# A change to a kernel

A Trainium2 kernel in raw Bass. Each change is traced through the code before it is run; then its result is given, and at the end why.

## The inputs

From the reference program:

~~~python
kernel_name = 'mk_gnn_resnorm_d4_gnn_r32_0c920b'
~~~

The reference program's inputs, by name, type and shape:

~~~text
x: float32 [50000, 128]
src: int32 [25000]
dst: int32 [25000]
edge_type_8: int32 [25000]
edge_weight: float32 [25000]
L0_gnn_p: float32 [128]
L0_gnn_w_ih: float32 [384, 128]
L0_gnn_w_hh: float32 [384, 128]
L0_gnn_b_ih: float32 [384]
L0_gnn_b_hh: float32 [384]
L0_gnn_W0: float32 [128, 128]
L1_gnn_W_pre: float32 [128, 256]
L1_gnn_b_pre: float32 [128]
L1_gnn_W_post: float32 [128, 1664]
L1_gnn_b_post: float32 [128]
L1_gnn_W_lin: float32 [128, 128]
L1_gnn_b_lin: float32 [128]
L2_gnn_Wq: float32 [128, 128]
L2_gnn_bq: float32 [128]
L2_gnn_Wk: float32 [128, 128]
L2_gnn_bk: float32 [128]
L2_gnn_Wv: float32 [128, 128]
L2_gnn_bv: float32 [128]
L2_gnn_Wo: float32 [128, 128]
L2_gnn_bo: float32 [128]
L2_gnn_edge_bias: float32 [8, 8]
L2_gnn_W1: float32 [128, 128]
L2_gnn_b1: float32 [128]
L2_gnn_W2: float32 [128, 128]
L2_gnn_b2: float32 [128]
L2_gnn_g1: float32 [128]
L2_gnn_be1: float32 [128]
L2_gnn_g2: float32 [128]
L2_gnn_be2: float32 [128]
L3_gnn_Wm: float32 [257, 128]
L3_gnn_bm: float32 [128]
L3_gnn_W1: float32 [256, 128]
L3_gnn_b1: float32 [128]
L3_gnn_W2: float32 [128, 128]
L3_gnn_b2: float32 [128]
~~~

## The kernel

This version passes the check below. Parts that the changes do not touch are left out, as marked.

~~~python
from contextlib import ExitStack
import concourse.bass as bass
from concourse import mybir
F32 = mybir.dt.float32
BF16 = mybir.dt.bfloat16
I32 = mybir.dt.int32
U32 = mybir.dt.uint32
ALU = mybir.AluOpType
ACT = mybir.ActivationFunctionType
AX = mybir.AxisListType.X
P = 128
TPG = 4
GROUP = P * TPG
TOP = 128
HEADS = 8
# ... lines 16 to 18 left out
ROOT = float(P) ** -0.5
# ... lines 20 to 40 left out
def tiles(ap):
    return ap.rearrange("p (t f) -> p t f", t=TPG)
# ... lines 43 to 46 left out
def wait(eng, sem, count):
    if not (isinstance(count, int) and count == 0):
        eng.wait_ge(sem, count)
# ... lines 50 to 74 left out
class Mem:
# ... lines 76 to 82 left out
    def sb(self, name, shape, dt=F32):
        return self.nc.alloc_sbuf_tensor(name, shape, dt)
    def ps(self, name):
        return self.nc.alloc_psum_tensor(name, [P, 512], F32)
    def sem(self, name):
        return self.nc.alloc_semaphore(name)
    def sems(self, name, n):
        return [self.sem(f"{name}{k}") for k in range(n)]
class Norm:
    def __init__(self, mem, name, S, per, squares=True, stats=False, by_scalar=False):
        self.per, self.mem = per, mem
# ... lines 94 to 100 left out
        self.var = [mem.sb(f"{name}_var{s}", [P, TPG]) for s in range(S)]
        self.rstd = [mem.sb(f"{name}_rstd{s}", [P, TPG]) for s in range(S)]
        self.summed = mem.sems(name + "_summed", S)
        self.rooted = mem.sems(name + "_rooted", S)
# ... lines 105 to 108 left out
        self.normed = mem.sems(name + "_normed", S)
# ... lines 110 to 114 left out
    def square(self, act, i, s, j, y):
        wait(act, self.summed[s], i * self.per + j)
        act.activation(self.sq[s][:, :, 0:P], y, ACT.Square, scale=ROOT).then_inc(self.squared[s], 1)
    def sums(self, dve, i, s, j):
        wait(dve, self.squared[s], self.nth(i, j))
        dve.tensor_reduce(self.var[s][:], self.sq[s][:], AX, ALU.add).then_inc(self.summed[s], 1)
    def moments(self, dve, i, s, y):
# ... lines 122 to 128 left out
        dve.tensor_scalar(self.var[s][:], self.mv[s][:, :, 1], EPS, None, ALU.add).then_inc(self.summed[s], 1)
    def root(self, pool, i, s, j, minus_half):
        wait(pool, self.summed[s], self.nth(i, j))
        pool.tensor_tensor(self.rstd[s][:], self.var[s][:], minus_half[:], ALU.pow).then_inc(self.rooted[s], 1)
    def root_by_scalar(self, act, i, s, j):
        wait(act, self.summed[s], self.nth(i, j))
        act.activation(self.rstd[s][:], self.var[s][:], ACT.Sqrt).then_inc(self.rooted[s], 1)
    def scale_by_scalar(self, act, i, s, j, out, y):
        wait(act, self.rooted[s], self.nth(i, j))
# ... lines 138 to 140 left out
        ins.then_inc(self.normed[s], 1)
    def wait_for_root(self, dve, i, s, j):
        wait(dve, self.rooted[s], self.nth(i, j))
# ... lines 144 to 153 left out
    def scale(self, dve, i, s, j, out, y):
        self.wait_for_root(dve, i, s, j)
        dve.tensor_tensor(tiles(out), tiles(y), over(self.rstd[s][:], P), ALU.mult).then_inc(self.normed[s], 1)
    def scale_moments(self, dve, i, s, j, out, y):
# ... lines 158 to 162 left out
        ins.then_inc(self.normed[s], 1)
def transpose_tiles(pe, out, rows, ident):
    for t in range(TPG):
        mm = pe.transpose(out[:, t:GROUP:TPG], rows[:, t * P:(t + 1) * P], ident[:])
    return mm
def rows_matmul(pe, out, cols, w, start=False, stop=False):
    for t in range(TPG):
        mm = pe.matmul(out[:, t * P:(t + 1) * P], cols[:, t:GROUP:TPG], w,
                       start=start, stop=stop, skip_group_check=True)
    return mm
def const_rows(pe, out, W, c):
    pe.matmul(out[:], W.ones3[:], W.const[:, c, :, :], start=True, stop=False, skip_group_check=True)
def groups_of(ap):
    return ap.rearrange("(g p t) f -> g p (t f)", p=P, t=TPG)
class Weights:
    def __init__(self, nc):
        mem = Mem(nc)
        square = lambda name: mem.sb("w_" + name, [P, P])
        self.ident = square("ident")
        self.heads = square("heads")
        self.ones = square("ones")
        self.pna_src = square("pna_src")
        self.pna_dense = square("pna_dense")
# ... lines 186 to 194 left out
        self.w1b = square("w1b")
        self.w2_msg = square("w2_msg")
        self.msg_src = square("msg_src")
        self.g2 = square("g2")
        self.be2 = square("be2")
        self.bo = square("bo")
# ... lines 201 to 206 stand in the diff
        self.msg_w = mem.sb("w_msg_w", [1, P])
        self.const = mem.sb("w_const", [3, C_ROWS, TPG, P], BF16)
        self.ones3 = mem.sb("w_ones3", [3, P], BF16)
        self.minus_half = mem.sb("w_minus_half", [P, TPG])
        self.cols = mem.sb("w_cols", [P, 16])
        self.b1_ffn = mem.sb("w_b1_ffn", [P, 1])
        self.b1_msg = mem.sb("w_b1_msg", [P, 1])
# ... lines 214 to 219 stand in the diff
    raw_post = mem.sb("f_post", [P, 13 * P])
    raw = {n: mem.sb("f_" + n, [P, P]) for n in ("linT", "pre", "w1", "w2", "wo", "w1b", "w2m", "wdT")}
    bias8 = mem.sb("f_bias8", [3 * TYPES, HEADS])
    bias_wide = mem.sb("f_bias_wide", [3 * TYPES, P])
    crow = mem.sb("f_crow", [1, C_ROWS * P])
    crow3 = mem.sb("f_crow3", [3, C_ROWS * P])
# ... lines 226 to 230 left out
    tmp = mem.sb("f_tmp", [P, P])
    bank = [mem.ps(f"f_bank{k}") for k in range(8)]
    loaded, made, step = mem.sem("f_loaded"), mem.sem("f_pool_made"), mem.sem("f_vector_step")
    linT_centred, block_made, block_copied = mem.sem("f_linT_centred"), mem.sem("f_block_made"), mem.sem("f_block_copied")
# ... lines 235 to 237 left out
    loads = [
# ... lines 239 to 241 left out
        (W.pna_src[:], A["L1_W_pre_srcT"]), (W.wq[:], A["L2_Wq"]),
# ... lines 243 to 245 left out
        (W.bo[:], A["L2_bo"].to_broadcast([P, P])), (W.cols[:, 0:10], A["columns"]),
    ] + [(rows[0:1, k, :], A["rows"][k:k + 1, :]) for k in range(5)]
    loads += [(bias8[k * TYPES:(k + 1) * TYPES, :], A["L2_edge_bias"]) for k in range(3)] + [(W.split[:], A["split"])]
    cols = W.cols
    with nc.Block() as block:
        @block.sync
        def _(sp):
            for out, src in loads:
                sp.dma_start(out, src).then_inc(loaded, 16)
        @block.gpsimd
        def _(pool):
            heads = W.heads[:].rearrange("p (h d) -> p h d", h=HEADS)
            depth = P // HEADS
            pool.memset(W.ident[:], 1.0).then_inc(made, 1)
            pool.memset(W.heads[:], float(depth) ** -0.5).then_inc(made, 1)
            pool.memset(W.minus_half[:], -0.5).then_inc(made, 1)
            pool.memset(W.ones[:], 1.0).then_inc(made, 1)
            pool.memset(W.ones3[:], 1.0).then_inc(made, 1)
            pool.wait_ge(made, 5)
            pool.affine_select(out=W.ident[:], in_=W.ident[:], compare_op=ALU.is_equal, fill=0.0,
                               base=0, pattern=[[1, P]], channel_multiplier=-1).then_inc(made, 1)
            pool.affine_select(out=heads, in_=heads, compare_op=ALU.is_ge, fill=0.0, base=0,
                               pattern=[[-depth, HEADS], [0, depth]], channel_multiplier=1).then_inc(made, 1)
            pool.wait_ge(made, 7)
            pool.affine_select(out=heads, in_=heads, compare_op=ALU.is_ge, fill=0.0, base=depth - 1,
                               pattern=[[depth, HEADS], [0, depth]], channel_multiplier=-1).then_inc(made, 1)
        @block.vector
        def _(dve):
            steps = [0]
            def then(ins):
                ins.then_inc(step, 1)
                steps[0] += 1
                dve.wait_ge(step, steps[0])
            def centre(out, src):
                mean = sums[0:src.shape[0], :]
                then(dve.tensor_reduce(mean, src, AX, ALU.add))
                then(dve.tensor_scalar(mean, mean, -1.0 / P, None, ALU.mult))
                then(dve.tensor_scalar(out, src, mean, None, ALU.add))
            def constant(c, r):
                then(dve.tensor_copy(crow[:, c * P:(c + 1) * P], r))
            def split(out, x, member):
                n, m = x.shape
                high, middle, low, sum_ = (part3[k][0:n, 0:m] for k in range(4))
# ... lines 289 to 292 left out
                then(dve.tensor_copy(low, x))
                then(dve.tensor_scalar(sum_, high, member[0], None, ALU.mult))
                then(dve.scalar_tensor_tensor(sum_, middle, member[1], sum_, ALU.mult, ALU.add))
                then(dve.scalar_tensor_tensor(sum_, low, member[2], sum_, ALU.mult, ALU.add))
# ... lines 297 to 299 left out
            dve.wait_ge(made, 8)
# ... lines 301 to 310 left out
            then(dve.tensor_scalar(W.g1c[:], W.ident[:], cols[:, G1:G1 + 1], None, ALU.mult))
            centre(W.g1c[:], W.g1c[:])
            then(dve.tensor_scalar(W.w1_ffn[:], raw["w1"][:], cols[:, G1:G1 + 1], None, ALU.mult))
            then(dve.tensor_tensor(row[:], rows[0:1, R_BE1, :], rows[0:1, R_B2_FFN, :], ALU.add))
            centre(row[:], row[:])
            constant(C_FFN, row[:])
            centre(row[:], rows[0:1, R_B2_MSG, :])
            constant(C_MSG, row[:])
            then(dve.tensor_copy(bias_wide[:].rearrange("p (h d) -> p h d", h=HEADS), over(bias8[:], P // HEADS)))
# ... lines 320 to 329 stand in the diff
                dve.wait_ge(own_made, k + 1)
                then(dve.tensor_copy(W.own[:, k, :], bank[4][:, 0:P]))
                then(dve.tensor_copy(row[:], bank[5][0:1, 0:P]))
                if k == 0:
                    centre(rows[0:1, R_B_LIN, :], rows[0:1, R_B_LIN, :])
                    then(dve.tensor_tensor(rows[0:1, R_B_LIN, :], rows[0:1, R_B_LIN, :], bank[5][0:1, P:2 * P], ALU.add))
# ... lines 336 to 346 stand in the diff
            constant(C_PNA_DENSE, row[:])
            dve.tensor_tensor(W.b1_ffn[:], cols[:, B1_FFN:B1_FFN + 1], bank[7][:, 0:1], ALU.add)
            dve.tensor_tensor(W.b1_msg[:], cols[:, B1_MSG:B1_MSG + 1], bank[7][:, 1:2], ALU.add)
            dve.tensor_tensor(W.w1a_edge[:], W.w1a[:], bank[7][:, P:2 * P], ALU.add).then_inc(rows_done, 1)
            dve.wait_ge(thrice_made, 1)
            then(dve.tensor_copy(crow3[:, 0:GROUP], bank[0][0:3, :]))
            then(dve.tensor_copy(crow3[:, GROUP:], bank[1][0:3, 0:C_ROWS * P - GROUP]))
            split(W.const[:], crow3[:], [W.ident[0:3, k:k + 1] for k in range(3)])
        @block.tensor
        def _(pe):
            pe.wait_ge(loaded, 16 * len(loads))
            pe.wait_ge(made, 8)
            pe.wait_ge(linT_centred, 1)
            for b in range(13):
                if b >= 4:
                    pe.wait_ge(block_copied, b - 3)
                pe.matmul(bank[b % 4][:, 0:P], raw_post[:, b * P:(b + 1) * P], raw["linT"][:],
                          start=True, stop=True).then_inc(block_made, 1)
            pe.matmul(bank[5][0:1, P:2 * P], cols[:, B_POST:B_POST + 1], raw["linT"][:], start=True, stop=True)
            for k in range(3):
                pe.wait_ge(csum_made, k + 1)
                pe.matmul(bank[5][0:1, 0:P], cols[:, B_PRE:B_PRE + 1], csum[:], start=True, stop=True)
                pe.matmul(bank[4][:, 0:P], raw["pre"][:], csum[:], start=True, stop=True).then_inc(own_made, 1)
            pe.wait_ge(std_made, 1)
            pe.matmul(bank[6][0:1, 0:P], W.ones[:, 0:1], tmp[:], start=True, stop=True)
            pe.matmul(bank[7][:, 0:1], raw["w1"][:], cols[:, BE1:BE1 + 1], start=True, stop=True)
            pe.matmul(bank[7][:, 1:2], raw["w1b"][:], cols[:, BM:BM + 1], start=True, stop=True)
# ... lines 374 to 377 left out
class EdgeData:
    def __init__(self, nc, plan):
        mem = Mem(nc)
        self.src0 = mem.sb("e_src0", [P, plan.LT], I32)
        self.src = mem.sb("e_src", [P, plan.LT], I32)
# ... lines 383 to 387 left out
        self.amp = mem.sb("e_amp", [P, plan.ET])
        self.att = mem.sb("e_att", [P, plan.ET])
    def add_low(self, nc, plan):
        self.low = Mem(nc).sb("e_low", [P, plan.EP], BF16)
    def add_keep(self, nc, plan):
        self.keep = Mem(nc).sb("e_keep", [P, plan.EP], BF16)
class OwnRows:
    def __init__(self, nc, plan):
        mem = Mem(nc)
        self.own = mem.sb("o_own", [P, plan.ET, 2])
        self.deg = mem.sb("o_deg", [P, plan.ET])
        self.half = mem.sb("o_half", [P, plan.ET])
    def root(self, mem, pool, Ed):
        rooted = mem.sem("o_rooted")
        pool.tensor_tensor(Ed.dinv[:], self.deg[:], self.half[:], ALU.pow).then_inc(rooted, 1)
        pool.wait_ge(rooted, 1)
        pool.tensor_copy(self.own[:, :, 1], Ed.dinv[:]).then_inc(rooted, 1)
        pool.wait_ge(rooted, 2)
    def scatter(self, mem, pool, D, Ed, plan, first, last):
        slot = [mem.sb(f"o_slot{u}_{first}", [P, TPG], I32) for u in range(2)]
        send = [mem.sb(f"o_send{u}_{first}", [P, TPG, 2]) for u in range(2)]
        slotted, moved = mem.sems(f"o_slotted_{first}_", 2), mem.sems(f"o_moved_{first}_", 2)
        def one_round(i):
            for u in range(2):
                at = bass.ds((i * 2 + u + first) * TPG, TPG)
                wait(pool, moved[u], i * 16 * TPG)
                pool.tensor_copy(slot[u][:], Ed.out[:, at]).then_inc(slotted[u], 1)
                pool.tensor_copy(send[u][:], self.own[:, at, :]).then_inc(slotted[u], 1)
# ... lines 416 to 428 left out
class Lookup:
    def __init__(self, mem, name, node, table, n):
        self.mem, self.node, self.table, self.n = mem, node, table, n
# ... lines 432 to 441 left out
    def take(self, pool, i, first, row, factor=None):
        at = bass.ds(first, self.n)
# ... lines 444 to 447 left out
def scan_rows(nc, A, D, W, plan):
    EG = plan.AG
    mem = Mem(nc)
    dst, prev = mem.sb("r_dst", [EG, GROUP], I32), mem.sb("r_prev", [EG, GROUP], I32)
    wt = mem.sb("r_wt", [EG, GROUP])
    keep, low = mem.sb("r_keep", [EG, GROUP], BF16), mem.sb("r_low", [EG, GROUP], BF16)
    ones, zeros = mem.sb("r_ones", [EG, GROUP]), mem.sb("r_zeros", [EG, GROUP])
    whole = mem.sb("r_whole", [EG, GROUP])
    part = [mem.sb(f"r_part{k}", [EG, GROUP]) for k in range(2)]
# ... lines 457 to 460 left out
    turned, back = mem.ps("r_turned"), mem.ps("r_back")
    loaded, step, stored = mem.sem("r_loaded"), mem.sem("r_vector_step"), mem.sem("r_stored")
    ends, lined, carried, entered, full = (mem.sem("r_" + n) for n in ("ends", "lined", "carried", "entered", "full"))
    with nc.Block() as block:
# ... lines 465 to 479 left out
            def then(ins):
                ins.then_inc(step, 1)
                steps[0] += 1
                dve.wait_ge(step, steps[0])
# ... lines 484 to 503 left out
        def _(pe):
            pe.wait_ge(ends, 1)
            last = slice(GROUP - 1, GROUP)
            for k, rows in enumerate((part[0], part[1], whole)):
                mm = pe.transpose(turned[0:1, k * P:k * P + EG], rows[:, last], W.ident[0:EG, 0:EG])
            mm.then_inc(lined, 1)
            pe.wait_ge(carried, 1)
            for k in range(2):
                mm = pe.matmul(back[0:EG, k:k + 1], carry[0:1, k, 0:EG], W.ones[0:1, 0:1], start=True, stop=True)
            mm.then_inc(entered, 1)
def edge_tables(nc, A, D, W, Ed, Own, plan):
    C, ET, EG = plan.C, plan.ET, plan.AG
    mem = Mem(nc)
    nxt = mem.sb("t_next", [P, ET], I32)
    dsti = mem.sb("t_dst", [P, ET], I32)
    cnt, end = mem.sb("t_cnt", [P, ET]), mem.sb("t_end", [P, ET])
    pos = mem.sb("t_pos", [P, ET], I32)
    base_i = mem.sb("t_base_i", [P, C], I32)
    base = mem.sb("t_base", [P, C, 2])
    loaded, step, stored = mem.sem("t_loaded"), mem.sem("t_vector_step"), mem.sem("t_stored")
    made, logged, tables = mem.sem("t_pool_made"), mem.sem("t_logged"), mem.sem("t_tables")
    NONE = float(1 << 22)
    LOADS = 7
    with nc.Block() as block:
        @block.sync
        def _(sp):
            tok = lambda ap: ap.rearrange("g (p t) -> p g t", t=TPG)
# ... lines 531 to 543 left out
            def then(ins):
                ins.then_inc(step, 1)
                steps[0] += 1
                dve.wait_ge(step, steps[0])
# ... lines 548 to 572 left out
def scores(nc, A, D, W, Ed, Own, plan, score):
    C, LAST = plan.C, plan.LAST
    mem = Mem(nc)
# ... lines 576 to 581 left out
    loaded, used = mem.sems("s_loaded", BUFS), mem.sem("s_used")
# ... lines 583 to 585 left out
    with nc.Block() as block:
        @block.sync
        def _(sp):
            sp.dma_start(pb[:], A["L0_p"].to_broadcast([P, P])).then_inc(p_loaded, 16)
            for n, (a, b, parts) in enumerate(chunks):
                if n >= BUFS:
                    sp.wait_ge(used, n - BUFS + 1)
                for lo, hi in pieces(parts):
                    src = bass.AP(tensor=A["x"].tensor, offset=(lo * C + a) * P,
# ... lines 595 to 613 left out
def top_nodes(nc, A, D, W, Ed, Own, plan, score, weight):
    C, LEVELS = plan.C, 3
    mem = Mem(nc)
# ... lines 617 to 635 left out
    step, loaded, made = mem.sem("k_step"), mem.sem("k_loaded"), mem.sem("k_made")
    best_found, best_stored, lists_loaded, val_loaded = (
        mem.sem("k_" + n) for n in ("best_found", "best_stored", "lists_loaded", "val_loaded"))
    found, rooted, tanhed = mem.sem("k_found"), mem.sem("k_rooted"), mem.sem("k_tanhed")
    normed, weighted, turned, copied, gates, opened, inner, newed = (
# ... lines 641 to 705 left out
            def then(ins):
                ins.then_inc(step, 1)
                steps[0] += 1
                dve.wait_ge(step, steps[0])
# ... lines 710 to 747 left out
class FeedForward:
    TURN, COPY, HIDDEN, GELU, PRODUCT, SQUARE, SUM, SCALE, JOIN, MOMENTS, LAST, STEPS = range(12)
    def __init__(self, mem, name, S, W, norm, j, last, jl, bank_wide, bank_rows, n, nT, h, y3, x, out):
        self.n, self.nT, self.h, self.y3, self.x, self.out = n, nT, h, y3, x, out
        self.S, self.W, self.norm, self.j, self.last, self.jl = S, W, norm, j, last, jl
        self.bw, self.br = bank_wide, bank_rows
        self.turned, self.copied, self.hidden, self.gelued, self.rows_made, self.joined, self.added = (
            mem.sems(name + "_" + n, S)
            for n in ("turned", "copied", "hidden", "gelued", "rows_made", "joined", "added"))
    def pe(self, pe, k, s, i):
        W = self.W
# ... lines 759 to 803 left out
def dense_pass(nc, A, D, W, Ed, plan):
    S, N, DG = plan.DS, plan.N, plan.DG
    mem = Mem(nc)
# ... lines 807 to 810 left out
    norm = Norm(mem, "dn", S, 5)
# ... lines 812 to 816 left out
    loaded, turned, copied, rows_made, residual, hidden, relued, st1, st2, st3, st4, biased = (sem[n] for n in names)
# ... lines 818 to 823 left out
    FF = SCALE2 + 1
    TURN3 = FF + ff.STEPS
    COPY3, HIDDEN, RELU, PRODUCT, RESIDUAL, SQUARE4, SUM4, SCALE4, STEPS = range(TURN3 + 1, TURN3 + 10)
    LAG = (0, 6, 17, 23)
    look = Lookup(mem, "dk", Ed.src0, D["node_row"], plan.LOOKUPS)
    look_at = [1 + q * (STEPS - 3) // plan.LOOKUPS for q in range(plan.LOOKUPS)]
    def part(ap, g):
        parts = P
        if isinstance(g, int) and g >= plan.NF:
            parts = max(0, (N - g * GROUP) // TPG)
        return bass.AP(tensor=ap.tensor, offset=g * GROUP * P, ap=[[TPG * P, parts], [1, TPG * P]]), parts
    with nc.Block() as block:
        @block.sync
        def _(sp):
            t1, t2, t3 = (groups_of(D[f"x{k}"]) for k in (1, 2, 3))
            def load(s, g):
                src, parts = part(A["x"], g)
                if parts == 0:
                    src, parts = part(A["x"], 0)
# ... lines 843 to 976 left out
        self.index, self.table, self.rows, self.mem = index, table, rows, mem
# ... lines 978 to 995 left out
def tok(ap, g):
    return over(ap[:, bass.ds(g * TPG, TPG)], P)
def pos(ap, g):
    return ap[:, bass.ds(g * GROUP, GROUP)]
def gcn_edges(nc, A, D, W, Ed, plan):
    S, rounds = plan.ES, plan.EG // plan.ES
    mem = Mem(nc)
    rows = lambda n: [mem.sb(f"g_{n}{s}", [P, GROUP]) for s in range(S)]
    src, own, x0, scaled, ownd, run, u, y, x1 = (rows(n) for n in ("src", "own", "x0", "scaled", "ownd", "run", "u", "y", "x1"))
    bank_src, bank_own, bank_out = ([mem.ps(f"g_{n}{s}") for s in range(S)] for n in ("bsrc", "bown", "bout"))
# ... lines 1006 to 1008 left out
    copied, weighted, turned, scanned, summed, made, mixed, masked, stored = (
# ... lines 1010 to 1012 left out
    WEIGH, TURN, SCAN, SUM, PRODUCT, OUTER, ADD, MOMENTS, SCALE, STEPS = range(10)
    AHEAD = TURN
    LAG = (0, 4)
    with nc.Block() as block:
        @block.gpsimd
        def _(pool):
# ... lines 1019 to 1021 left out
            def step(k, s, i):
                if another(i, rounds):
# ... lines 1024 to 1026 left out
                    if k == AHEAD + TPG:
                        wait(pool, copied[s], i + 1)
# ... lines 1029 to 1034 left out
        def _(act):
            def step(k, s, i):
                if k == WEIGH:
                    gown.arrived(act, i, s)
                    wait(act, mixed[s], 2 * i)
                    act.copy(x0[s][:], own[s][:]).then_inc(copied[s], 1)
# ... lines 1041 to 1044 left out
        def _(dve):
            dve.memset(run[S - 1][:], 0.0).then_inc(began, 1)
            dve.wait_ge(began, 1)
            def step(k, s, i):
                g = i * S + s
                if k == WEIGH:
                    gsrc.arrived(dve, i, s)
                    dve.tensor_tensor(tiles(scaled[s][:]), tiles(src[s][:]), tok(Ed.coef, g), ALU.mult).then_inc(weighted[s], 1)
                    gown.arrived(dve, i, s)
                    dve.tensor_tensor(tiles(ownd[s][:]), tiles(own[s][:]), tok(Ed.dinv, g), ALU.mult).then_inc(weighted[s], 1)
                if k == SCAN:
                    wait(dve, masked[s], 32 * i + 32)
                    wait(dve, turned[s], i + 1)
                    wait(dve, scanned[s - 1], i + 1 if s else i)
                    dve.tensor_tensor_scan(run[s][:], pos(Ed.keep, g), bank_src[s][:], run[s - 1][:, GROUP - 1:GROUP],
                                           ALU.mult, ALU.add).then_inc(scanned[s], 1)
                if k == SUM:
                    wait(dve, scanned[s], i + 1)
                    dve.tensor_tensor(u[s][:], run[s][:], bank_own[s][:], ALU.add).then_inc(summed[s], 1)
                if k == OUTER:
                    wait(dve, made[s], i + 1)
                    dve.tensor_tensor(tiles(y[s][:]), tiles(bank_out[s][:]), tok(Ed.dinv, g), ALU.mult).then_inc(mixed[s], 1)
                if k == ADD:
                    wait(dve, mixed[s], 2 * i + 1)
                    wait(dve, copied[s], i + 1)
                    dve.tensor_tensor(y[s][:], y[s][:], x0[s][:], ALU.add).then_inc(mixed[s], 1)
                if k == MOMENTS:
                    wait(dve, mixed[s], 2 * i + 2)
                    last.moments(dve, i, s, y[s])
                if k == SCALE:
                    wait(dve, stored[s], 16 * i)
                    last.scale_moments(dve, i, s, 0, x1[s], y[s])
            in_turns(dve, rounds, LAG, STEPS, step)
        @block.tensor
        def _(pe):
            def step(k, s, i):
                if k == TURN:
                    wait(pe, weighted[s], 2 * i + 2)
                    wait(pe, summed[s], i)
                    transpose_tiles(pe, bank_src[s], scaled[s], W.ident)
                    transpose_tiles(pe, bank_own[s], ownd[s], W.ident).then_inc(turned[s], 1)
                if k == PRODUCT:
                    wait(pe, summed[s], i + 1)
                    wait(pe, mixed[s], 2 * i)
                    rows_matmul(pe, bank_out[s], u[s], W.gru[:], start=True, stop=True).then_inc(made[s], 1)
            in_turns(pe, rounds, LAG, STEPS, step)
        @block.sync
        def _(sp):
            def step(k, s, i):
                g = i * S + s
                if k == WEIGH:
                    for mask, row in ((Ed.keep, D["keep"]), (Ed.low, D["low"])):
                        sp.dma_start(pos(mask, g), row[bass.ds(g, 1), :].to_broadcast([P, GROUP])).then_inc(masked[s], 16)
                if k == SCALE:
                    wait(sp, last.normed[s], i + 1)
                    sp.dma_start(table[g + plan.DG], x1[s][:]).then_inc(stored[s], 16)
            in_turns(sp, rounds, LAG, STEPS, step)
            if plan.AG > plan.EG:
                for g in range(plan.EG, plan.AG):
                    sp.dma_start(pos(Ed.low, g), D["low"][g:g + 1, :].to_broadcast([P, GROUP])).then_inc(padded, 16)
                sp.wait_ge(padded, 16 * (plan.AG - plan.EG))
            for s in range(S):
                sp.wait_ge(stored[s], 16 * rounds)
def pna_edges(nc, A, D, W, Ed, plan):
    S, rounds = plan.ES, plan.EG // plan.ES
    mem = Mem(nc)
    rows = lambda n: [mem.sb(f"p_{n}{s}", [P, GROUP]) for s in range(S)]
# ... lines 1112 to 1134 stand in the diff
            def load_own(s, i):
                sp.dma_start(own[s][:], tin[i * S + s + plan.DG]).then_inc(loaded[s], 16)
            def load_counts(s, i):
                sp.dma_start(rc[s][:], D["rcount"][bass.ds(i * S + s, 1), :].to_broadcast([P, GROUP])).then_inc(counted[s], 16)
            for s in range(S):
                load_own(s, 0)
                load_counts(s, 0)
            def step(k, s, i):
                if k == COPY and another(i, rounds):
                    wait(sp, turned[s], 2 * i + 2)
                    load_own(s, i + 1)
                if k == SUBTRACT and another(i, rounds):
                    wait(sp, averaged[s], 2 * i + 2)
                    load_counts(s, i + 1)
                if k == SCALE:
                    wait(sp, norm.normed[s], i + 1)
                    sp.dma_start(tout[i * S + s + plan.DG], x2[s][:]).then_inc(stored[s], 16)
            in_turns(sp, rounds, LAG, STEPS, step, tail=1)
            for s in range(S):
                sp.wait_ge(stored[s], 16 * rounds)
        @block.gpsimd
        def _(pool):
            if plan.AG > plan.EG:
                pool.memset(Ed.dst[:, plan.EG * TPG:], 0)
# ... lines 1159 to 1164 stand in the diff
                        gsrc.begin(pool, i + 1, s, (i + 1) * S + s)
                    gsrc.tile(pool, s, AHEAD.index(k))
                if k in LOOK:
                    if k == LOOK[0]:
                        look[s].begin(pool, i, (i * S + s) * TPG, 2)
                    look[s].fetch(pool, LOOK.index(k))
                if k == SUM:
                    norm.root(pool, i, s, 0, W.minus_half)
                    look[s].take(pool, i, (i * S + s) * TPG, Ed.dst)
# ... lines 1174 to 1229 stand in the diff
        def _(dve):
            norm.set_eps(dve, began)
            for k, rows_ in enumerate((mx, mn, s1, s2)):
                dve.memset(rows_[S - 1][:], 0.0).then_inc(began, 1)
            dve.wait_ge(began, S + 4)
            end = slice(GROUP - 1, GROUP)
# ... lines 1236 to 1250 stand in the diff
                    dve.tensor_tensor(var[s][:], s2[s][:], rc[s][:], ALU.mult).then_inc(averaged[s], 1)
                if k == SUBTRACT:
                    wait(dve, averaged[s], 2 * i + 2)
                    wait(dve, m2_made[s], i + 1)
                    dve.tensor_tensor(var[s][:], var[s][:], m2[s][:], ALU.subtract).then_inc(var_made[s], 1)
# ... lines 1256 to 1275 stand in the diff
def attention_edges(nc, A, D, W, Ed, plan):
    S, rounds = plan.AS, plan.A_ROUNDS
    mem = Mem(nc)
    rows = lambda n: [mem.sb(f"a_{n}{s}", [P, GROUP]) for s in range(S)]
    src, own, srcT, ownT, q, qk = (rows(n) for n in ("src", "own", "srcT", "ownT", "q", "qk"))
    fade, prob, pv, den, acc, x2b = (rows(n) for n in ("fade", "prob", "pv", "den", "acc", "x2b"))
# ... lines 1282 to 1285 left out
    v = srcT
    wide, sums = [mem.ps(f"a_wide{s}") for s in range(S)], [mem.ps(f"a_sums{s}") for s in range(S)]
    norm = Norm(mem, "an", S, 2)
    last = Norm(Mem(nc), "al", S, 1, squares=False, stats=True)
    ff = FeedForward(mem, "af", S, W, norm, 0, last, 0, wide, sums,
                     n=prob, nT=srcT, h=ownT, y3=fade, x=x2b, out=x3)
    gsrc = Gather(mem, "as", S, Ed.src, D["x2"], src)
    gown = Gather(mem, "ao", S, Ed.dst, D["x2"], own)
    (turned, copied, q_made, q_moved, k_made, v_made, v_moved, matched, hot_made, logits, peaked, differed, exped, valued,
     scanned, divided, out_made, residual, loaded, stored) = (mem.sems("a_" + n, S) for n in (
        "turned", "copied", "q_made", "q_moved", "k_made", "v_made", "v_moved", "matched", "hot_made", "logits", "peaked", "differed",
        "exped", "valued", "scanned", "divided", "out_made", "residual", "loaded", "stored"))
    wide_inv, widened = qk, mem.sems("a_widened", S)
    den_turned, inverted, spread = mem.sems("a_den_turned", S), mem.sems("a_inverted", S), mem.sems("a_spread", S)
# ... lines 1300 to 1302 left out
    BQc, BKc, BVc = (W.cols[:, k:k + 1] for k in (BQ, BK, BV))
    (TURN, COPY, PROJECT, MOVE, MATCH, LOGITS, PEAK, DIFFER, FADE, EXP, ACCUMULATE, VALUES, INVERT, WIDEN, SPREAD,
     DIVIDE, PRODUCT, RESIDUAL, SQUARE, SUM, SCALE, FF) = range(22)
    STEPS = FF + ff.STEPS
    AHEAD_SRC, AHEAD_OWN = range(PROJECT, PROJECT + 3 * TPG, 3), range(SPREAD + 1, SPREAD + 1 + 3 * TPG, 3)
    LAG = (0, 8, 14)
    with nc.Block() as block:
        @block.sync
        def _(sp):
            def load(s, i):
                sp.dma_start(typ[s][:], A["type_row"][bass.ds(i * S + s, 1), :].to_broadcast([3 * TYPES, GROUP])).then_inc(loaded[s], 16)
            for s in range(S):
                load(s, 0)
            def step(k, s, i):
# ... lines 1317 to 1319 left out
                if k == FF + ff.LAST:
                    wait(sp, last.normed[s], i + 1)
                    sp.dma_start(tout[i * S + s + plan.DG], x3[s][:]).then_inc(stored[s], 16)
            in_turns(sp, rounds, LAG, STEPS, step, tail=1)
            for s in range(S):
                sp.wait_ge(stored[s], 16 * rounds)
        @block.gpsimd
        def _(pool):
# ... lines 1328 to 1330 left out
            def step(k, s, i):
# ... lines 1332 to 1338 left out
                if k == COPY:
                    gown.arrived(pool, i, s)
                    wait(pool, ff.joined[s], i)
                    pool.tensor_tensor(tiles(x2b[s][:]), tiles(own[s][:]), each(W.be2[:], TPG), ALU.add).then_inc(ff.added[s], 1)
# ... lines 1343 to 1347 left out
        def _(pe):
            def step(k, s, i):
                if k == TURN:
                    gsrc.arrived(pe, i, s)
                    wait(pe, norm.normed[s], 2 * i)
                    transpose_tiles(pe, wide[s], src[s], W.ident).then_inc(turned[s], 1)
                    gown.arrived(pe, i, s)
                    transpose_tiles(pe, sums[s], own[s], W.ident).then_inc(turned[s], 1)
                if k == PROJECT:
                    wait(pe, copied[s], 2 * i + 2)
                    pe.matmul(sums[s][:], W.wq[:], ownT[s][:], start=True, stop=True).then_inc(q_made[s], 1)
# ... lines 1359 to 1367 left out
                if k == VALUES:
                    wait(pe, scanned[s], 2 * i + 1)
                    for t in range(TPG):
                        mm = pe.matmul(wide[s][:, t * HEADS:(t + 1) * HEADS], den[s][:, t:GROUP:TPG], W.ident[:, 0:P:P // HEADS],
                                       start=True, stop=True)
                    mm.then_inc(den_turned[s], 1)
                if k == SPREAD:
                    wait(pe, widened[s], i + 1)
                    for t in range(TPG):
                        mm = pe.transpose(wide[s][:, t:GROUP:TPG], wide_inv[s][:, t * P:(t + 1) * P], W.ident[:])
# ... lines 1378 to 1412 left out
        def _(dve):
# ... lines 1414 to 1418 left out
            end = slice(GROUP - 1, GROUP)
# ... lines 1420 to 1472 left out
def message_edges(nc, A, D, W, Ed, plan):
    S, rounds = plan.ES, plan.EG // plan.ES
    mem = Mem(nc)
    rows = lambda n: [mem.sb(f"m_{n}{s}", [P, GROUP]) for s in range(S)]
    src, own, srcT, ownT, mx, h, y, x4 = (rows(n) for n in ("src", "own", "srcT", "ownT", "mx", "h", "y", "x4"))
    wrow = [mem.sb(f"m_wrow{s}", [1, GROUP]) for s in range(S)]
    oslot = [mem.sb(f"m_oslot{s}", [P, TPG], I32) for s in range(S)]
    bank = [[mem.ps(f"m_b{s}{k}") for k in range(4)] for s in range(S)]
    norm = Norm(mem, "mn", S, 1, by_scalar=True)
    gsrc = Gather(mem, "mg", S, Ed.src, D["x3"], src)
    turned, copied, made, scanned, hidden, relued, out_made, residual, loaded, oslotted, stored = (
# ... lines 1484 to 1487 left out
    TURN, COPY, SOURCE, OWN, HIDDEN, RELU, PRODUCT, RESIDUAL, SQUARE, SUM, SCALE, SCATTER = range(12)
    STEPS = SCATTER + TPG
    AHEAD = range(COPY, COPY + 2 * TPG, 2)
    LAG = (0, 7)
# ... lines 1492 to 1593 left out
def build(nc, A, out, nodes, edges):
    plan = Plan(nodes, edges)
    EG, AG, R = plan.EG, plan.AG, plan.R
# ... lines 1597 to 1607 left out
    W = Weights(nc)
    with nc.cleanup_on_exit():
        fold_weights(nc, A, W)
    Ed = EdgeData(nc, plan)
# ... lines 1612 to 1614 left out
        mem = Mem(nc)
# ... lines 1616 to 1675 left out
def kernel(**inputs):
# ... lines 1677 to 1682 left out
    for name, v in arrays.items():
        fed["in_" + name] = v
        A[name] = nc.dram_tensor("in_" + name, v.shape, mybir.dt.from_np(v.dtype), kind="ExternalInput").ap()
# ... lines 1686 to 1689 left out
~~~

## The check

Each version is built for the chip and then run in the instruction-level simulator with its race detector on. The run must end, and the outputs must be finite and agree with the reference within bounds. A version can fail by a data race, a semaphore race, a deadlock, NaN or inf, wrong values, a read of memory that it has not written, or a refusal by the build. The simulator fills memory that was never written with NaN and refuses most reads of bytes that still belong to an earlier tile.

## Change 1, to the kernel above

~~~diff
--- before.py
+++ after.py
@@ -201,6 +201,7 @@
         self.gru = square("gru")
         self.gru_dense = square("gru_dense")
         self.post = mem.sb("w_post", [P, 13, P])
+        self.post_x = self.post[:, X_BLOCK, :]
         self.own = mem.sb("w_own", [P, 3, P])
         self.head_bias = mem.sb("w_head_bias", [3 * TYPES, P], BF16)
         self.split = mem.sb("w_split", [3 * TYPES, 4])
@@ -214,6 +215,11 @@
 G1, BE1, B1_FFN, BQ, BK, BV, B1_MSG, BM, B_POST, B_PRE = range(10)
 C_FFN, C_MSG, C_WO, C_PNA_DENSE, C_PNA = range(5)
 C_ROWS = C_PNA + 3
+STATS, SCALERS = 4, 3
+MX, MN, MEAN, STD = range(STATS)
+X_BLOCK = STATS * SCALERS
+def stat_block(n, k):
+    return n * SCALERS + k
 R_BE1, R_B2_FFN, R_B2_MSG, R_B_LIN, R_BO, R_MADE = range(6)
 def fold_weights(nc, A, W):
     mem = Mem(nc)
@@ -320,10 +326,11 @@
             split(W.head_bias[:], bias_wide[:], [W.split[:, k + 1:k + 2] for k in range(3)])
             for b in range(13):
                 dve.wait_ge(block_made, b + 1)
-                dve.tensor_copy(W.post[:, b, :], bank[b % 4][:, 0:P]).then_inc(block_copied, 1)
+                to = X_BLOCK if b == 0 else stat_block((b - 1) % STATS, (b - 1) // STATS)
+                dve.tensor_copy(W.post[:, to, :], bank[b % 4][:, 0:P]).then_inc(block_copied, 1)
             dve.wait_ge(block_copied, 13)
             for k in range(3):
-                mx, mn, mean = (W.post[:, 1 + 4 * k + n, :] for n in range(3))
+                mx, mn, mean = (W.post[:, stat_block(n, k), :] for n in (MX, MN, MEAN))
                 then(dve.tensor_tensor(csum[:], mx, mn, ALU.add))
                 dve.tensor_tensor(csum[:], csum[:], mean, ALU.add).then_inc(csum_made, 1)
                 then(dve.tensor_scalar(mn, mn, -1.0, None, ALU.mult))
@@ -336,11 +343,11 @@
                     then(dve.tensor_tensor(row[:], row[:], rows[0:1, R_B_LIN, :], ALU.add))
                 constant(C_PNA + k, row[:])
             then(dve.tensor_scalar(tmp[:], W.ident[:], -1.0 / P, None, ALU.add))
-            then(dve.tensor_tensor(W.pna_dense[:], W.post[:, 0, :], tmp[:], ALU.add))
+            then(dve.tensor_tensor(W.pna_dense[:], W.post_x, tmp[:], ALU.add))
             then(dve.tensor_tensor(W.own[:, 0, :], W.own[:, 0, :], W.pna_dense[:], ALU.add))
             ln2 = 0.6931471805599453
-            then(dve.scalar_tensor_tensor(tmp[:], W.post[:, 8, :], ln2, W.post[:, 4, :], ALU.mult, ALU.add))
-            then(dve.scalar_tensor_tensor(tmp[:], W.post[:, 12, :], 1.0 / ln2, tmp[:], ALU.mult, ALU.add))
+            then(dve.scalar_tensor_tensor(tmp[:], W.post[:, stat_block(STD, 1), :], ln2, W.post[:, stat_block(STD, 0), :], ALU.mult, ALU.add))
+            then(dve.scalar_tensor_tensor(tmp[:], W.post[:, stat_block(STD, 2), :], 1.0 / ln2, tmp[:], ALU.mult, ALU.add))
             dve.tensor_scalar(tmp[:], tmp[:], EPS ** 0.5, None, ALU.mult).then_inc(std_made, 1)
             dve.wait_ge(last_made, 1)
             then(dve.tensor_tensor(row[:], rows[0:1, R_B_LIN, :], bank[6][0:1, 0:P], ALU.add))
@@ -1112,23 +1119,31 @@
     src, own, srcT, ownT, neg, sqr, rc = (rows(n) for n in ("src", "own", "srcT", "ownT", "neg", "sqr", "rc"))
     mx, mn, s1, s2, mean, var = (rows(n) for n in ("mx", "mn", "s1", "s2", "mean", "var"))
     y, x2 = (rows(n) for n in ("y", "x2"))
-    m2, std, ya = sqr, var, neg
-    bank = [[mem.ps(f"p_b{s}{k}") for k in range(4)] for s in range(S)]
+    m2, std = sqr, var
+    amp, att = ([mem.sb(f"p_{n}{s}", [P, TPG]) for s in range(S)] for n in ("amp", "att"))
+    bank_src, bank_own = ([mem.ps(f"p_{n}{s}") for s in range(S)] for n in ("bsrc", "bown"))
+    bank_out = [mem.ps(f"p_bout{t}") for t in range(TPG)]
+    part = lambda t, k: bank_out[t][:, k * P:(k + 1) * P]
     norm = Norm(mem, "pn", S, 1)
     gsrc = Gather(mem, "pg", S, Ed.src, D["x1"], src)
     look = [Lookup(mem, f"pk{s}", Ed.dst0, D["node_row"], TPG) for s in range(S)]
-    (turned, copied, made, negated, squared, scanned, averaged, m2_made, var_made, rooted, mixed,
+    (turned, copied, made, negated, squared, scanned, averaged, m2_made, var_made, rooted, scalers,
      loaded, stored) = (mem.sems("p_" + n, S) for n in (
         "turned", "copied", "made", "negated", "squared", "scanned", "averaged", "m2_made", "var_made", "rooted",
-        "mixed", "loaded", "stored"))
-    sums_made, counted = mem.sems("p_sums_made", S), mem.sems("p_counted", S)
+        "scalers", "loaded", "stored"))
+    tile_made, plain, amped, mixed = (mem.sems("p_" + n, S) for n in ("tile_made", "plain", "amped", "mixed"))
+    counted = mem.sems("p_counted", S)
     began = mem.sem("p_began")
     tin, tout = groups_of(D["x1"]), groups_of(D["x2"])
-    TURN = 0
-    (COPY, SOURCE, OWN, SCAN, MEAN, EXTREMES, SUBTRACT, CLAMP, ROOT, DEVIATION, SCALERS, ADD, ADD2, SQUARE, SUM,
-     SCALE, STEPS) = range(TURN + 1, TURN + 18)
-    AHEAD, LOOK = (COPY, SOURCE, SCAN, EXTREMES), (OWN, MEAN, SUBTRACT, CLAMP)
-    LAG = (0, 6)
+    TURN, COPY, SOURCE, SCAN, MEAN_, SUBTRACT, CLAMP, ROOT = range(8)
+    PRODUCT = 12
+    PRODUCTS = (PRODUCT, PRODUCT + 2, PRODUCT + 3, PRODUCT + 4)
+    MIX = (PRODUCT + 1, PRODUCT + 3, PRODUCT + 5, PRODUCT + 6)
+    SQUARE, SUM, SCALE, STEPS = range(PRODUCT + 7, PRODUCT + 11)
+    STEPS = 2 * (PRODUCT - 1)
+    AHEAD, LOOK = (COPY, SOURCE, SCAN, MEAN_), (SUBTRACT, CLAMP, ROOT, ROOT + 1)
+    LAG = (0, PRODUCT - 1)
+    assert SCALE < STEPS
     with nc.Block() as block:
         @block.sync
         def _(sp):
@@ -1159,6 +1174,11 @@
             for s in range(S):
                 gsrc.fetch(pool, 0, s, s)
             def step(k, s, i):
+                if k == TURN:
+                    at = bass.ds((i * S + s) * TPG, TPG)
+                    wait(pool, mixed[s], TPG * i)
+                    pool.tensor_copy(amp[s][:], Ed.amp[:, at]).then_inc(scalers[s], 1)
+                    pool.tensor_copy(att[s][:], Ed.att[:, at]).then_inc(scalers[s], 1)
                 if k in AHEAD and another(i, rounds):
                     if k == AHEAD[0]:
                         wait(pool, turned[s], 2 * i + 1)
@@ -1174,56 +1194,63 @@
             in_turns(pool, rounds, LAG, STEPS, step, tail=1)
         @block.tensor
         def _(pe):
-            def products(s, n, cols, stop=False):
-                for k in range(3):
-                    mm = rows_matmul(pe, bank[s][1 + k], cols[s], W.post[:, 1 + 4 * k + n, :], stop=stop)
-                return mm
+            def products(s, i, t):
+                out = bank_out[t][:, 0:SCALERS * P]
+                at = slice(t, GROUP, TPG)
+                if s:
+                    wait(pe, mixed[0], TPG * i + t + 1)
+                elif not (isinstance(i, int) and i == 0):
+                    pe.wait_ge(mixed[S - 1], TPG * i - TPG + t + 1)
+                pe.matmul(out, W.ones3[:], W.const[:, C_PNA:C_PNA + SCALERS, 0, :], start=True, stop=False, skip_group_check=True)
+                pe.matmul(out, ownT[s][:, at], W.own[:], start=False, stop=False, skip_group_check=True)
+                for n, cols in ((MX, mx), (MN, mn), (MEAN, mean), (STD, std)):
+                    mm = pe.matmul(out, cols[s][:, at], W.post[:, stat_block(n, 0):stat_block(n, SCALERS), :],
+                                   start=False, stop=n == STD, skip_group_check=True)
+                mm.then_inc(tile_made[s], 1)
             def step(k, s, i):
                 if k == TURN:
                     gsrc.arrived(pe, i, s)
-                    wait(pe, mixed[s], 4 * i)
-                    transpose_tiles(pe, bank[s][0], src[s], W.ident).then_inc(turned[s], 1)
+                    wait(pe, scanned[s], 4 * i)
+                    transpose_tiles(pe, bank_src[s], src[s], W.ident).then_inc(turned[s], 1)
                     wait(pe, loaded[s], 16 * i + 16)
-                    transpose_tiles(pe, bank[s][1], own[s], W.ident).then_inc(turned[s], 1)
+                    transpose_tiles(pe, bank_own[s], own[s], W.ident).then_inc(turned[s], 1)
                 if k == SOURCE:
                     wait(pe, copied[s], 2 * i + 1)
-                    pe.matmul(bank[s][0][:], W.pna_src[:], srcT[s][:], start=True, stop=True).then_inc(made[s], 1)
-                if k == OWN:
-                    wait(pe, copied[s], 2 * i + 2)
-                    for b in range(3):
-                        const_rows(pe, bank[s][1 + b], W, C_PNA + b)
-                        rows_matmul(pe, bank[s][1 + b], ownT[s], W.own[:, b, :])
-                if k == EXTREMES:
-                    wait(pe, scanned[s], 4 * i + 4)
-                    products(s, 0, mx)
-                    products(s, 1, mn)
-                if k == SUBTRACT:
-                    wait(pe, averaged[s], 2 * i + 1)
-                    products(s, 2, mean)
-                if k == DEVIATION:
-                    wait(pe, rooted[s], i + 1)
-                    products(s, 3, std, stop=True).then_inc(sums_made[s], 1)
+                    pe.matmul(bank_src[s][:], W.pna_src[:], srcT[s][:], start=True, stop=True).then_inc(made[s], 1)
+                if k in PRODUCTS:
+                    if k == PRODUCT:
+                        wait(pe, copied[s], 2 * i + 2)
+                        wait(pe, scanned[s], 4 * i + 4)
+                        wait(pe, averaged[s], 2 * i + 1)
+                        wait(pe, rooted[s], i + 1)
+                    products(s, i, PRODUCTS.index(k))
             in_turns(pe, rounds, LAG, STEPS, step)
         @block.scalar
         def _(act):
             def step(k, s, i):
                 if k == COPY:
                     wait(act, turned[s], 2 * i + 1)
-                    act.copy(srcT[s][:], bank[s][0][:]).then_inc(copied[s], 1)
+                    act.copy(srcT[s][:], bank_src[s][:]).then_inc(copied[s], 1)
                     wait(act, turned[s], 2 * i + 2)
-                    act.copy(ownT[s][:], bank[s][1][:]).then_inc(copied[s], 1)
-                if k == OWN:
+                    act.copy(ownT[s][:], bank_own[s][:]).then_inc(copied[s], 1)
+                if k == SCAN:
                     wait(act, made[s], i + 1)
-                    act.activation(sqr[s][:], bank[s][0][:], ACT.Square).then_inc(squared[s], 1)
-                    act.activation(neg[s][:], bank[s][0][:], ACT.Copy, scale=-1.0).then_inc(negated[s], 1)
-                if k == EXTREMES:
+                    act.activation(neg[s][:], bank_src[s][:], ACT.Copy, scale=-1.0).then_inc(negated[s], 1)
+                    act.activation(sqr[s][:], bank_src[s][:], ACT.Square).then_inc(squared[s], 1)
+                if k == MEAN_:
                     wait(act, averaged[s], 2 * i + 1)
                     act.activation(m2[s][:], mean[s][:], ACT.Square).then_inc(m2_made[s], 1)
                 if k == ROOT:
                     wait(act, var_made[s], 2 * i + 2)
                     act.activation(std[s][:], var[s][:], ACT.Sqrt).then_inc(rooted[s], 1)
+                if k in MIX:
+                    t = MIX.index(k)
+                    if t == 0:
+                        wait(act, norm.normed[s], i)
+                    wait(act, tile_made[s], TPG * i + t + 1)
+                    act.copy(y[s][:, t * P:(t + 1) * P], part(t, 0)).then_inc(plain[s], 1)
                 if k == SQUARE:
-                    wait(act, mixed[s], 4 * i + 4)
+                    wait(act, mixed[s], TPG * i + TPG)
                     norm.square(act, i, s, 0, tiles(y[s][:]))
             in_turns(act, rounds, LAG, STEPS, step)
         @block.vector
@@ -1236,15 +1263,15 @@
             def step(k, s, i):
                 g = i * S + s
                 if k == SCAN:
-                    wait(dve, made[s], i + 1)
+                    wait(dve, scanned[s - 1], 4 * (i + 1 if s else i))
+                    wait(dve, tile_made[s], TPG * i)
+                    wait(dve, negated[s], i + 1)
+                    dve.tensor_tensor_scan(mn[s][:], pos(Ed.low, g), neg[s][:], mn[s - 1][:, end], ALU.add, ALU.max).then_inc(scanned[s], 1)
                     wait(dve, squared[s], i + 1)
-                    wait(dve, negated[s], i + 1)
-                    wait(dve, scanned[s - 1], 4 * (i + 1 if s else i))
-                    dve.tensor_tensor_scan(s1[s][:], pos(Ed.keep, g), bank[s][0][:], s1[s - 1][:, end], ALU.mult, ALU.add).then_inc(scanned[s], 1)
-                    dve.tensor_tensor_scan(mx[s][:], pos(Ed.low, g), bank[s][0][:], mx[s - 1][:, end], ALU.add, ALU.max).then_inc(scanned[s], 1)
                     dve.tensor_tensor_scan(s2[s][:], pos(Ed.keep, g), sqr[s][:], s2[s - 1][:, end], ALU.mult, ALU.add).then_inc(scanned[s], 1)
-                    dve.tensor_tensor_scan(mn[s][:], pos(Ed.low, g), neg[s][:], mn[s - 1][:, end], ALU.add, ALU.max).then_inc(scanned[s], 1)
-                if k == MEAN:
+                    dve.tensor_tensor_scan(s1[s][:], pos(Ed.keep, g), bank_src[s][:], s1[s - 1][:, end], ALU.mult, ALU.add).then_inc(scanned[s], 1)
+                    dve.tensor_tensor_scan(mx[s][:], pos(Ed.low, g), bank_src[s][:], mx[s - 1][:, end], ALU.add, ALU.max).then_inc(scanned[s], 1)
+                if k == MEAN_:
                     wait(dve, counted[s], 16 * i + 16)
                     wait(dve, scanned[s], 4 * i + 4)
                     dve.tensor_tensor(mean[s][:], s1[s][:], rc[s][:], ALU.mult).then_inc(averaged[s], 1)
@@ -1256,20 +1283,19 @@
                 if k == CLAMP:
                     wait(dve, var_made[s], 2 * i + 1)
                     dve.tensor_scalar(var[s][:], var[s][:], 0.0, EPS, ALU.max, ALU.add).then_inc(var_made[s], 1)
-                if k == SCALERS:
-                    wait(dve, sums_made[s], i + 1)
-                    dve.tensor_tensor(tiles(ya[s][:]), tiles(bank[s][2][:]), tok(Ed.amp, g), ALU.mult).then_inc(mixed[s], 1)
-                    dve.tensor_tensor(tiles(y[s][:]), tiles(bank[s][3][:]), tok(Ed.att, g), ALU.mult).then_inc(mixed[s], 1)
-                if k == ADD:
-                    wait(dve, mixed[s], 4 * i + 2)
-                    dve.tensor_tensor(ya[s][:], ya[s][:], bank[s][1][:], ALU.add).then_inc(mixed[s], 1)
-                if k == ADD2:
-                    wait(dve, mixed[s], 4 * i + 3)
-                    dve.tensor_tensor(y[s][:], y[s][:], ya[s][:], ALU.add).then_inc(mixed[s], 1)
+                if k in MIX:
+                    t = MIX.index(k)
+                    c = slice(t * P, (t + 1) * P)
+                    if t == 0:
+                        wait(dve, scalers[s], 2 * i + 2)
+                    wait(dve, plain[s], TPG * i + t + 1)
+                    dve.scalar_tensor_tensor(y[s][:, c], part(t, 1), amp[s][:, t:t + 1], y[s][:, c], ALU.mult, ALU.add).then_inc(amped[s], 1)
+                    wait(dve, amped[s], TPG * i + t + 1)
+                    dve.scalar_tensor_tensor(y[s][:, c], part(t, 2), att[s][:, t:t + 1], y[s][:, c], ALU.mult, ALU.add).then_inc(mixed[s], 1)
                 if k == SUM:
                     norm.sums(dve, i, s, 0)
                 if k == SCALE:
-                    wait(dve, mixed[s], 4 * i + 4)
+                    wait(dve, mixed[s], TPG * i + TPG)
                     wait(dve, stored[s], 16 * i)
                     norm.scale(dve, i, s, 0, x2[s][:], y[s][:])
             in_turns(dve, rounds, LAG, STEPS, step)
~~~

### Trace

1. Hunks in order.
- `Weights`: view `post_x` = block 12 of `W.post`.
- Constants `STATS`, `SCALERS` = 4, 3; `MX..STD`; `X_BLOCK` = 12; `stat_block` = 3n + k.
- `fold_weights`: copies into `W.post` permuted; readers renamed.
- `pna_edges` memory: `ya` dropped; `amp`, `att` [128, 4]; PSUM `bank_src`, `bank_own` per slot, four shared `bank_out`; semaphores `scalers`, `tile_made`, `plain`, `amped`; new step numbers, `LAG = (0, 11)`.
- Pool: copies of `amp`, `att` at TURN.
- PE: `products` per tile, 384 columns; new waits.
- Act: negate before square, new MIX copy.
- DVE: scans reordered, MIX replaces SCALERS/ADD/ADD2.

2. Permutation. Old b = 1 + 4k + n, so n = (b−1) % 4, k = (b−1) // 4. b=1 → 0, b=2 → 3, b=5 → 1, b=12 → 11, b=0 → 12: a bijection. Old blocks 4, 8, 12 are STD with k = 0, 1, 2, as rewritten. `stat_block(n, 0):stat_block(n, 3)` is 3n:3n+3, the three scalers in order; STD gives 9:12, short of block 12. The module name `MEAN` = 2 is not shadowed, since the step is now `MEAN_`. Both `range` unpackings match: 8 names, and 4 names for 19..22.

3. Schedule. `LAG` has two entries, so S = 2. PRODUCTS = 12, 14, 15, 16; MIX = 13, 15, 17, 18; SQUARE 19, SUM 20, SCALE 21; STEPS 22; LOOK = 5..8. `in_turns` is left out. By its arguments slot 1 runs 11 steps behind: slot 0 at step k pairs with slot 1 at k−11, or at k+11 of the previous round.

4. Space and operands. PSUM: 2 + 2 + 4 = 8 banks, as before. Each product writes 384 fp32 ≤ 512 into one bank. Moving operands: `W.const[:, 4:7, 0, :]` is [3, 3, 128] bf16 against bf16 `ones3`; `W.own[:]` is [128, 3, 128] fp32. The later dims step within the partition row. The old `const_rows` added all four t-slices across the bank; `W.const[:]` is filled from `crow3` of width C_ROWS·128, which has no t axis. The broadcasting write in `split` is left out. `scalar_tensor_tensor` takes one PSUM input, one SBUF input and an SBUF pointer scalar, all from partition 0. The first matmul has `start=True` on all 128 partitions, and each bank holds one group.

5. Values. y = part0 + amp·part1 + att·part2, matching old bank 1 + amp·bank 2 + att·bank 3. Tile t uses `cols[:, t:GROUP:TPG]`, as `rows_matmul` did, and lands at `y[:, t*P:(t+1)*P]` with `amp[s][:, t]` = `Ed.amp[:, g*TPG + t]`.

6. Shared `bank_out[t]`. Can PE overwrite it before the other slot has mixed it? Slot 1, i=0, t=0 waits `mixed[0]` ≥ 1; t=3 waits ≥ 4. Slot 0, i=1, t=0 waits `mixed[1]` ≥ 4−4+1 = 1; i=2, t=2 waits ≥ 7. DVE increments `mixed` once per tile, on its last read. The first read is covered by `wait(dve, amped[s], ...)`, and Act's read by `wait(dve, plain[s], ...)`. Act and DVE never share the bank at once because of that `plain` wait and PE's waits on `mixed`. Closed.

7. `bank_src[s]`. Writers: TURN transposes, SOURCE matmul. TURN of round i waits `scanned[s]` ≥ 4i, after both PSUM scans of round i−1; those sit behind `negated` and `squared`, so Act's reads are finished as well. SOURCE waits `copied[s]` ≥ 2i+1. In SCAN the `mn` scan reads SBUF only; `wait(dve, squared[s], i + 1)` precedes the two scans that read `bank_src`, so Act and DVE do not meet there. The dropped `made` wait is carried by Act's `wait(act, made[s], i + 1)` through `negated`.

8. `bank_own[s]`. The old guard `wait(pe, mixed[s], 4 * i)` is gone. The round i−1 reader is the `ownT` copy; PE waited `copied[s]` ≥ 2(i−1)+2 at PRODUCT of round i−1, earlier in its own stream. That closes it.

9. `ownT[s]`, `srcT[s]` overwrite at COPY of round i. Is PE finished with round i−1's reads? Act's own MIX t=3 of round i−1 waited `tile_made[s]` ≥ 4i, and its SCAN waited `made[s]` ≥ i. Both precede COPY in Act's stream. `tile_made` sits on the last matmul; the Trainium skill, "TensorE: Matmul & The Clock Gate", states that matmuls complete in program order.

10. `mx`, `mn`, `mean`, `var`/`std`. `wait(dve, tile_made[s], TPG * i)` precedes the scans, MEAN_ and SUBTRACT, so PE's reads are over. The carry read of `mx[s-1]` is covered by `wait(dve, scanned[s - 1], ...)`, which also orders the overwrite after the other slot's carry read. PE's reads at PRODUCT wait `scanned` 4i+4, `averaged` 2i+1, `rooted` i+1.

11. `neg`, `sqr`/`m2`. Act writes them at SCAN after `made` ≥ i+1, behind TURN's `scanned` ≥ 4i: prior scans done. The remaining prior reader is SUBTRACT reading `m2`; Act's ROOT of round i−1 waited `var_made` ≥ 2i. The `m2` write waits `averaged` 2i+1, issued after `scanned` 4i+4, so the `s2` scan has read `sqr`. The `mean` overwrite follows `m2_made` waited in round i−1.

12. `y[s]`. Act's copy at t=0 waits `norm.normed[s]` ≥ i, so the scale of round i−1 has read it. Act's own square of round i−1 is ordered through squared → summed → rooted → normed. DVE's chain per tile is plain → amped → mixed; SQUARE and SCALE wait 4i+4.

13. `amp`, `att`. Pool writes after `mixed[s]` ≥ 4i, behind all reads of round i−1. DVE waits `scalers[s]` ≥ 2i+2, the full count; round i+1's increments need `mixed` ≥ 4i+4, so no other increment can meet the wait. Likewise `amped` and `plain` have one producer each. `Ed.amp` was already read in this phase.

14. Deadlock, in ticks T = step of slot 0; slot 1 at T−11. Slot 1 mixes at T = 24, 26, 28, 29; slot 0's next products fall at 34..38. Slot 0 mixes at 13, 15, 17, 18; slot 1's products fall at 23, 25, 26, 27. All backward. SCAN: slot 1 at T=14 needs slot 0's at 3; slot 0 at 25 needs slot 1's at 14. Same-tick pairs: SCAN (DVE after Act), MEAN_ (Act after DVE), MIX (DVE after Act), SUM (Pool after DVE), SCALE (SP after DVE), step 15 (PE tile 2 waits only on the other slot's earlier mix). T=15 pairs MIX of one slot with MEAN_ of the other: in either order DVE's MEAN_ needs only `scanned` and `counted`, and Act's MIX needs only PE, so no cycle arises even when Act copies first. Pool's TURN at 22 needs the mix at 18. SP's `load_own` at COPY and `load_counts` at SUBTRACT keep their waits. Gather and Lookup internals are left out; `begin`, four fetches (5..8) and `take` (20) keep their order.

15. Weighing. No printed line shows a fault. The riskiest new access is PE's `start=True` write into the shared `bank_out[t]`, closed by `wait(pe, mixed[0], TPG * i + t + 1)` and `pe.wait_ge(mixed[S - 1], TPG * i - TPG + t + 1)`. Residual risk lies in the unprinted `in_turns` and in the builder's handling of 3-D moving operands. The forecast is a pass.

Verdict before the run: it passes the check (chance of passing: 80 in 100).

### Result

The version passed the check. It also gave the right result on a Trainium2 chip.

## Why change 1 passed

A near version failed with a data race:

~~~text
PsumBankConflict: PSUM bank conflict (core 0): Activation READ(p_bsrc0) and the earlier DVE READ(p_bsrc0) both use PSUM bank 0, partitions 0-31, and nothing orders them: the earlier instruction is DVE instruction #4128 and engine Activation is only synchronized with DVE instructions through #4120.
[cut]
~~~

From that version to this one:

~~~diff
--- before.py
+++ after.py
@@ -1236,6 +1236,6 @@
                 if k == SCAN:
                     wait(act, made[s], i + 1)
+                    act.activation(neg[s][:], bank_src[s][:], ACT.Copy, scale=-1.0).then_inc(negated[s], 1)
                     act.activation(sqr[s][:], bank_src[s][:], ACT.Square).then_inc(squared[s], 1)
-                    act.activation(neg[s][:], bank_src[s][:], ACT.Copy, scale=-1.0).then_inc(negated[s], 1)
                 if k == MEAN_:
                     wait(act, averaged[s], 2 * i + 1)
@@ -1264,13 +1264,12 @@
                 g = i * S + s
                 if k == SCAN:
-                    wait(dve, made[s], i + 1)
                     wait(dve, scanned[s - 1], 4 * (i + 1 if s else i))
                     wait(dve, tile_made[s], TPG * i)
+                    wait(dve, negated[s], i + 1)
+                    dve.tensor_tensor_scan(mn[s][:], pos(Ed.low, g), neg[s][:], mn[s - 1][:, end], ALU.add, ALU.max).then_inc(scanned[s], 1)
+                    wait(dve, squared[s], i + 1)
+                    dve.tensor_tensor_scan(s2[s][:], pos(Ed.keep, g), sqr[s][:], s2[s - 1][:, end], ALU.mult, ALU.add).then_inc(scanned[s], 1)
                     dve.tensor_tensor_scan(s1[s][:], pos(Ed.keep, g), bank_src[s][:], s1[s - 1][:, end], ALU.mult, ALU.add).then_inc(scanned[s], 1)
                     dve.tensor_tensor_scan(mx[s][:], pos(Ed.low, g), bank_src[s][:], mx[s - 1][:, end], ALU.add, ALU.max).then_inc(scanned[s], 1)
-                    wait(dve, squared[s], i + 1)
-                    dve.tensor_tensor_scan(s2[s][:], pos(Ed.keep, g), sqr[s][:], s2[s - 1][:, end], ALU.mult, ALU.add).then_inc(scanned[s], 1)
-                    wait(dve, negated[s], i + 1)
-                    dve.tensor_tensor_scan(mn[s][:], pos(Ed.low, g), neg[s][:], mn[s - 1][:, end], ALU.add, ALU.max).then_inc(scanned[s], 1)
                 if k == MEAN_:
                     wait(dve, counted[s], 16 * i + 16)
~~~

The weak place is `bank_src[s]` in `pna_edges`. After the SOURCE matmul both Activation (the `neg` and `sqr` activations) and DVE (the `s1` and `mx` scans) read this one bank, and both now do so at step SCAN. The Trainium skill, "PSUM — Partial Sum Buffer", states the rule: two different engines on one bank and 32-partition quadrant at once collide, read against read included. The message applies the same rule.

This version keeps them apart with `wait(dve, negated[s], i + 1)` and `wait(dve, squared[s], i + 1)`, which both stand before the two scans that read `bank_src[s][:]`. The kernel before the change had the same two waits ahead of all four scans.

In the near version only `made`, `scanned` and `tile_made` were waited on before the `s1` and `mx` scans; the `squared` and `negated` waits came after them. DVE and Activation were both released by `made[s]`, which matches the message: Activation READ(p_bsrc0) unordered against DVE instruction #4128, synchronized only through #4120. #4128 is the `s1` or `mx` scan, the only DVE reads of this bank; the message does not say which. The swap of the two activations does not close the conflict; the moved waits do.

The shared `bank_out[t]` is held by PE's waits on `mixed` and by `wait(dve, plain[s], TPG * i + t + 1)`; no run of a version without them is shown.

The trace in hindsight. The forecast was right. Step 7 decided it: it put `wait(dve, squared[s], i + 1)` ahead of the two scans of `bank_src`, the place where the near version failed. Step 15 ranked `bank_out[t]` as the riskiest access, not this one.

Steps 3 and 14 took the 11-step offset from the arguments of the left-out `in_turns`. Step 4 rested on the left-out write in `split` for slice 0 of `W.const`, and step 14 on left-out Gather and Lookup code. The pass, with the right result on the chip, settles these for this run, and also the doubt about 3-D moving operands.

To carry over. When scans or activations that read one PSUM bank from ScalarE and VectorE are reordered, check that a wait that covers each of the other engine's earlier reads stands before the first read of that bank; a shared wait on the producing matmul does not order two readers.
